# A change to a kernel

A Trainium2 kernel in raw Bass. Each change is traced through the code before it is run; then its result is given, and at the end why.

## The inputs

The reference program's inputs, by name, type and shape:

~~~text
x: float32 [128, 768]
src: int32 [2176]
dst: int32 [2176]
edge_attr_256: float32 [2176, 256]
L0_gnn_Wn: float32 [768, 768]
L0_gnn_bn: float32 [768]
L0_gnn_We: float32 [768, 256]
L0_gnn_be: float32 [768]
L0_gnn_W1: float32 [3, 768, 1536]
L0_gnn_b1: float32 [3, 768]
L0_gnn_ln_g: float32 [3, 768]
L0_gnn_ln_b: float32 [3, 768]
L0_gnn_W2: float32 [3, 768, 768]
L0_gnn_b2: float32 [3, 768]
L0_gnn_Wqkv: float32 [2304, 768]
L0_gnn_bqkv: float32 [2304]
L0_gnn_Wo: float32 [768, 768]
L0_gnn_bo: float32 [768]
L1_gnn_W: float32 [64, 64]
L1_gnn_attn_l: float32 [1, 12, 64]
L1_gnn_attn_r: float32 [1, 12, 64]
L1_gnn_W_res: float32 [64, 64]
L2_gnn_W1: float32 [768, 768]
L2_gnn_att_src1: float32 [768]
L2_gnn_att_dst1: float32 [768]
L2_gnn_b1: float32 [768]
L2_gnn_W2: float32 [768, 768]
L2_gnn_att_src2: float32 [768]
L2_gnn_att_dst2: float32 [768]
L2_gnn_b2: float32 [768]
L3_gnn_W1: float32 [768, 1024]
L3_gnn_a_src1: float32 [4, 256]
L3_gnn_a_dst1: float32 [4, 256]
L3_gnn_b1: float32 [1024]
L3_gnn_g1: float32 [1024]
L3_gnn_be1: float32 [1024]
L3_gnn_Wr1: float32 [768, 1024]
L3_gnn_br1: float32 [1024]
L3_gnn_W2: float32 [1024, 768]
L3_gnn_a_src2: float32 [1, 768]
L3_gnn_a_dst2: float32 [1, 768]
L3_gnn_b2: float32 [768]
L3_gnn_g2: float32 [768]
L3_gnn_be2: float32 [768]
L3_gnn_Wr2: float32 [1024, 768]
L3_gnn_br2: float32 [768]
~~~

## The kernel

This version passes the check below. Parts that the changes do not touch are left out, as marked.

~~~python
import concourse.bass as bass
from concourse import mybir
from contextlib import ExitStack
F32 = mybir.dt.float32
BF16 = mybir.dt.bfloat16
F32R = mybir.dt.float32r
I32 = mybir.dt.int32
ALU = mybir.AluOpType
ACT = mybir.ActivationFunctionType
AX = mybir.AxisListType
P = 128
D = 768
DE = 256
E = 2176
EC = E // P
KC = D // P
HALF = D // 2
HC = 3
LAYERS = 3
H0, DH = 8, 96
H1, O1 = 12, 64
H3, O3 = 4, 256
D3 = H3 * O3
K3 = D3 // P
SLOPE = 0.2
EPS = 1e-5
MASKED = -1e30
UNIT = 1536
REGION = 9
RING = 2 * REGION
U_WN, U_WE, U_LAYER, U_Q, U_K, U_V, U_WO, U_C1, U_C2 = 0, 3, 9, 36, 39, 42, 45, 48, 51
U_G1, U_R1, U_G2, U_R2, U_END = 54, 58, 62, 66, 70
PRELUDE = 4
EDGE_CUTS = [0, 6, 12, EC]
EDGE_PARTS = len(EDGE_CUTS) - 1
# ... lines 36 to 72 left out
ROW_LEN = [sum(n for _, n in g) for g in ROWS]
ROW_COLS = [n // P for n in ROW_LEN]
# ... lines 75 to 80 left out
COL_BE, COL_C1B, COL_G1G, COL_G1B, COL_LNG = 0, KC, 2 * KC, 2 * KC + K3, 2 * KC + 2 * K3
COL_LNB = COL_LNG + LAYERS * KC
COL_R1B = COL_LNB + LAYERS * KC
COLS = COL_R1B + K3
# ... lines 85 to 91 stand in the diff
def gnn_kernel(nc, x_in, src_in, dst_in, edge_in, stream_in, cols_in, rows_in, blk_in, blka_in, att_in, out):
    ctx = ExitStack()
    with ctx:
        def sb(name, shape, dt=F32):
            return ctx.enter_context(nc.sbuf_tensor(name, shape, dt))
        sems = {}
        def sem(name):
            if name not in sems:
                sems[name] = ctx.enter_context(nc.semaphore(name))
            return sems[name]
        def sb_under(name, shape, parts):
            with nc.sbuf_tensor(name, shape, F32) as whole:
                pass
            return whole, [sb(*p) for p in parts]
# ... lines 106 to 114 left out
        cols = sb("cols", [P, COLS])
        warm = sb("warm", [P, 512], BF16)
        ident = sb("ident", [P, P])
        identb = sb("identb", [P, P], BF16)
        onesf = sb("onesf", [P, P])
# ... lines 120 to 126 stand in the diff
        mask1 = sb("mask1", [P, 4, P], BF16)
        mask2 = sb("mask2", [P, 4, P], BF16)
        deg = sb("deg", [P, 1])
        degB = sb("degB", [P, P])
# ... lines 131 to 144 stand in the diff
        mhalf = sb("mhalf", [P, 1])
        rstd = sb("rstd", [P, 1])
        small = sb("small", [P, 64])
        bd = sb("bd", [P, 2 * P])
        blk = sb("blk", [P, 2 * O1])
        blka = sb("blka", [O1, 2 * O1 + 2 * H1])
        wlr = sb("wlr", [P, 2 * H1])
        RG = 2 * H1 * P + 4 * D + 4 * H0 * P - D
        with nc.sbuf_tensor("edge_parts", [P, EC * (2 * P + DE)], F32R) as edge_parts:
            pass
        region, (_, act_parts) = sb_under("region", [P, RG], [
            ("region_head", [P, RG - 6 * D], F32), ("act_parts", [P, 6 * D], F32R)])
        deep_high, deep_low = (act_parts[:, i * D3:(i + 1) * D3].rearrange("p (k n) -> p k n", k=K3) for i in (1, 2))
# ... lines 158 to 163 stand in the diff
        src_edge = edge_parts[:, EC * P:EC * (2 * P + DE)].rearrange("p (k n) -> p k n", k=EC)
        E0 = (REGION - 3) * UNIT
        features = ring[:, E0:E0 + EC * DE].rearrange("p (k n) -> p k n", k=EC)
        features_low = lows_r[:, E0:E0 + EC * DE].rearrange("p (k n) -> p k n", k=EC)
        assert EC * DE <= 3 * UNIT
# ... lines 169 to 179 left out
        e12 = part(A0, H1 * P).rearrange("p (h n) -> p h n", h=H1)
# ... lines 181 to 191 left out
        bank = [ctx.enter_context(nc.psum_tensor(f"bank{i}", [P, 512], F32)) for i in range(8)]
        A, T, G = bank[0:4], bank[4:6], bank[6:8]
        NB = [G[0], G[1], A[0], A[1]]
        hidden_banks = [A[0:2] if l % 2 == 0 else G for l in range(LAYERS)]
        spare_banks = [G if l % 2 == 0 else A[0:2] for l in range(LAYERS)]
# ... lines 197 to 201 left out
        def _(sp):
# ... lines 203 to 206 left out
            def load_edges(i):
                k = slice(EDGE_CUTS[i], EDGE_CUTS[i + 1])
                sp.dma_start(features[:, k, :], edge_in[:, k, :]).then_inc(sem(f"edges{i}_in"), 16)
            def load_vectors(name):
                at, n = ATT_AT[name]
                sp.dma_start(att[name], att_in[:, at:at + n].partition_broadcast(P)).then_inc(sem(name + "_att_in"), 16)
            sp.dma_start(x[:, :], x_in).then_inc(sem("x_in"), 16)
            load(0, place(0), 0)
            sp.dma_start(edge_idx[:, EC:2 * EC], dst_in).then_inc(sem("dst_in"), 16)
            sp.dma_start(edge_idx[:, 0:EC], src_in).then_inc(sem("src_in"), 16)
            sp.dma_start(rows_f, rows_in).then_inc(sem("rows_in"), 16)
# ... lines 218 to 220 left out
            sp.dma_start(blka[:, :], blka_in).then_inc(sem("blka_in"), 16)
            sp.dma_start(cols[:, :], cols_in).then_inc(sem("cols_in"), 16)
# ... lines 223 to 225 left out
            at = col = 0
            for g in range(2):
                sp.dma_start(scratch[:, at:at + ROW_LEN[g]].rearrange("j (p c) -> p j c", c=ROW_COLS[g]),
                             parts[:, :, col:col + ROW_COLS[g]]).then_inc(sem("row_scratch"), 16)
                at += ROW_LEN[g]
                col += ROW_COLS[g]
            for j in range(REGION):
                if j < PRELUDE:
                    sp.wait_ge(sem(f"weights{j}_in"), 16)
# ... lines 235 to 242 stand in the diff
                                     scratch[:, g * ROW_LEN[0]:g * ROW_LEN[0] + ROW_LEN[g]]
                                     ).then_inc(sem("rows_ready"), 16)
            sp.dma_start(blk[:, :], blk_in).then_inc(sem("blk_in"), 16)
            load_vectors("c1")
            def layer_read(l, j):
                sp.wait_ge(sem("hidden_read" if j < 6 else "update_read"),
# ... lines 249 to 254 left out
            def follow(u):
                j = u % REGION
                sp.wait_ge(sem(f"weights{j}_in"), 16 * (u // REGION - (0 if j < PRELUDE else 1)))
# ... lines 258 to 263 left out
            for u in range(U_C1, U_C2):
                sp.wait_ge(sem(f"weights{u % REGION}_in"), 16 * (U_Q // REGION + (1 if u % REGION < PRELUDE else 0)))
# ... lines 266 to 301 left out
        def _(pool):
# ... lines 303 to 305 left out
            pool.memset(onesf[:, :], 1.0).then_inc(sem("constants"), 1)
            pool.memset(ones3[:, :], 1.0).then_inc(sem("constants"), 1)
# ... lines 308 to 321 left out
            def subtract_high(l, j):
                u = slice(j * UNIT, (j + 1) * UNIT)
                pool.wait_ge(sem("weight_high"), REGION * l + (j + 1))
# ... lines 325 to 341 left out
        def _(pe):
            def keep_warm(bank_, n):
                for _ in range(n):
# ... lines 345 to 355 stand in the diff
            def products(u0, bank_, lhsT, chunks, half, w, ks, ready=None, stop=False):
                for k in ks:
                    b = (half * chunks + k) * w
# ... lines 359 to 379 left out
            def late_products(u0, bank_, parts_, chunks, half, w, passes=("high", "low"), ready=None, ks=None,
                              stop=False, after_rows=False):
                high, low = parts_
# ... lines 383 to 402 left out
            def late_project(u0, banks, parts_, done, row=None, at=0, ready=None, more=None):
                for half in range(2):
                    mm = late_products(u0, banks[half], parts_, KC, half, HALF, ready=ready if half == 0 else None,
                                       stop=row is None, after_rows=row is None)
                    if row is not None:
                        mm = add_row(banks[half], row, at + half * HALF, HALF)
# ... lines 409 to 414 stand in the diff
                        pe.wait_ge(sem("actT"), n + k // HC)
                return ready
            def transposes(src, banks, done, per=HC, n=KC):
                for c in range(n):
                    mm = pe.transpose(banks[c // per][:, (c % per) * P:(c % per + 1) * P],
# ... lines 420 to 442 stand in the diff
            pe.wait_ge(sem("ident"), 1)
# ... lines 444 to 465 stand in the diff
                    for k in range(2):
                        o = place(U_WE) + k * D + c * P
# ... lines 468 to 510 stand in the diff
            def low_products(bank_, b0, xs, ks):
                for k in ks:
                    _, low, _, ready = xs[k]
                    b = b0 + k * HALF
# ... lines 515 to 518 left out
            def after(*waits):
                def ready():
                    for name, value in waits:
# ... lines 522 to 528 stand in the diff
                        after(*([("agg_high", 2 * l + (1 + k // HC))] if k % HC == 0 else [])),
# ... lines 530 to 536 stand in the diff
                    first_rows(spare_banks[l], "b1", (l + 1) * D, HALF, stop=True)
                keep_warm(T[0], W_NORM - (5 if l + 1 < LAYERS else 3))
                for c in range(KC):
# ... lines 540 to 549 left out
                xs = [(hid_high[:, k, :], hid_low[:, k, :],
                       after(("hid_high", KC * l + (k + 1))),
                       after(("hid_low", 2 * l + (1 + k // HC)))) for k in range(KC)]
                for half in range(2):
                    high_products(l, A[2 + half], (2 * 2 * KC + half * KC) * HALF, xs).then_inc(sem("update_read"), 1)
                for part_ in range(2):
                    for half in range(2):
                        mm = low_products(A[2 + half], (2 * 2 * KC + half * KC) * HALF, xs,
# ... lines 558 to 564 stand in the diff
                layer(l)
            for half in range(2):
                if half == 1:
                    first_rows(A[0:2], "bqkv", 0, HALF)
                pe.wait_ge(sem("nodes"), 2 * LAYERS + half + 1)
                for c in range(HC):
                    cc = half * HC + c
                    mm = pe.transpose(T[half][:, c * P:(c + 1) * P], nodes[:, cc * P:(cc + 1) * P], ident[:, :])
                mm.then_inc(sem("actT_psum"), 1)
# ... lines 574 to 613 left out
            for half in range(2):
                pe.wait_ge(sem("attended"), half + 1)
                for c in range(HC):
                    cc = half * HC + c
# ... lines 618 to 621 left out
            def x_transposes(n):
                keep_warm(G[0], W_BLOCK)
                for half in range(2):
                    pe.wait_ge(sem("x_ready"), 2 * n + half + 1)
                    for c in range(HC):
                        cc = half * HC + c
                        mm = pe.transpose(T[half][:, c * P:(c + 1) * P], x[:, cc * P:(cc + 1) * P], ident[:, :])
                    mm.then_inc(sem("actT_psum"), 1)
# ... lines 630 to 633 left out
            pe.wait_ge(sem("masks"), 2)
# ... lines 635 to 758 left out
            late_products(U_G1, A[1], (act_high, act_low), KC, 1, 512, ["low"], stop=True).then_inc(sem("g1_proj"), 1)
# ... lines 760 to 790 left out
            def tail_products(which, ks=range(K3)):
                for k in ks:
                    b = (K3 + k) * HALF
                    u, at = U_R2 + b // UNIT, b % UNIT
                    wh, wl = high_place(u) + at, place(u) + at
                    if which == "low weights":
                        if (u, at) in TAIL_LOWS:
                            pe.wait_ge(sem("tail_low"), TAIL_LOWS.index((u, at)) + 1)
# ... lines 799 to 811 left out
            pe.matmul(A[2][:, 0:HALF], ident[:, :], x[:, 0:HALF], start=False, stop=True).then_inc(sem("r2_proj"), 1)
# ... lines 813 to 823 left out
            tail_products("low weights").then_inc(sem("r2_proj"), 1)
        @block.scalar
        def _(act):
            def copy_actT(n):
                for half in range(2):
                    act.wait_ge(sem("actT_psum"), n + half + 1)
                    act.copy(actT[:, half * HC:(half + 1) * HC, :].rearrange("p k n -> p (k n)"),
                             T[half][:, 0:HALF]).then_inc(sem("actT"), 1)
            def high_part(l, j):
# ... lines 833 to 866 stand in the diff
                for j in range(early):
                    high_part(l + 1, j)
                for dst, done in ((hid_high, "hid_high"), (hidT, "hid_full")):
# ... lines 870 to 877 left out
            act.wait_ge(sem("cols_in"), 16)
# ... lines 879 to 885 left out
            def late_high(u):
                act.wait_ge(sem(f"weights{u % REGION}_in"), 16 * (u // REGION + (1 if u % REGION < PRELUDE else 0)))
# ... lines 888 to 894 left out
            for half in range(2):
                act.wait_ge(sem("k_proj"), half + 1)
                act.copy(k_nat[:, half * HALF:(half + 1) * HALF], A[2 + half][:, 0:HALF]).then_inc(sem("k_nat"), 1)
# ... lines 898 to 1005 left out
            def pair_raw(p):
                act.wait_ge(sem("conv_logits"), CONV["g1"] + p + 1)
                for h in range(2):
                    ins = act.activation(e4[:, 2 * p + h, :], G[0][:, h * P:(h + 1) * P], ACT.Identity,
                                         bias=small[:, H3 + 2 * p + h:H3 + 2 * p + h + 1])
                ins.then_inc(sem("conv_raw"), 1)
            def pair_exponentials(p):
                act.wait_ge(sem("conv_max"), CONV["g1"] + p + 1)
                for h in range(2 * p, 2 * p + 2):
                    ins = act.activation(e4[:, h, :], e4[:, h, :], ACT.Exp, bias=small[:, 8 + h:9 + h])
# ... lines 1016 to 1032 left out
            for c in range(K3):
                if c % 2 == 0:
                    act.wait_ge(sem("g1_normT_psum"), c // 2 + 1)
                act.activation(hidT[:, c, :], NB[c // 2][:, (c % 2) * P:(c % 2 + 1) * P], ACT.Relu,
                               bias=cols[:, COL_G1B + c:COL_G1B + c + 1],
                               scale=cols[:, COL_G1G + c:COL_G1G + c + 1]).then_inc(sem("g1_relu"), 1)
# ... lines 1039 to 1047 left out
        def _(v):
            done = [0]
            def step(ins):
                done[0] = done[0] + 1
                ins.then_inc(sem("vector_step"), 1)
                v.wait_ge(sem("vector_step"), done[0])
            v.wait_ge(sem("iotas"), 2)
            v.tensor_scalar(ident[:, :], iota_i[:, 0:P], 0.0, None, ALU.is_equal).then_inc(sem("ident"), 1)
            step(v.tensor_copy(colf[:, :], iota_i[:, P:2 * P]))
            v.wait_ge(sem("rows_in"), 16)
            step(v.tensor_copy(parts[:, 0, :], rows_f[:, :]))
            step(v.tensor_tensor(rows_r[:, :], rows_f[:, :], parts[:, 0, :], ALU.subtract))
# ... lines 1060 to 1065 stand in the diff
            cb = colf[:, :].unsqueeze(1).broadcast_to([P, EC, P])
            v.tensor_tensor(dst_hot, edge_f[:, EC:2 * EC].unsqueeze(2).broadcast_to([P, EC, P]), cb,
# ... lines 1068 to 1075 stand in the diff
                v.tensor_tensor(lows_r[:, u], ring[:, u], highs_r[:, u].bitcast(F32), ALU.subtract
                                ).then_inc(sem("weight_low"), 1)
            def feature_low(i):
                k = slice(EDGE_CUTS[i], EDGE_CUTS[i + 1])
# ... lines 1080 to 1117 stand in the diff
            def row_stats(n):
                row_variance()
                v.wait_ge(sem("ln_rstd"), n + 1)
            def normalise(dst, src):
# ... lines 1122 to 1124 left out
            def half_of(t, half):
                return t[:, half * HC:(half + 1) * HC, :].rearrange("p k n -> p (k n)")
            def low_copies(n, banks, high, low, high_ready, done):
                for half in range(2):
# ... lines 1129 to 1153 stand in the diff
                                    half_of(agg_high, half).bitcast(F32), ALU.subtract).then_inc(sem("agg_low"), 1)
                for j in (3, 4, 5):
                    low_part(l, j)
                hb = hidden_banks[l]
                for half in range(2):
                    v.wait_ge(sem("hidden_proj"), 2 * l + (half + 1))
# ... lines 1160 to 1170 stand in the diff
                    v.tensor_tensor(half_of(hid_low, half), half_of(hidT, half),
                                    half_of(hid_high, half).bitcast(F32), ALU.subtract).then_inc(sem("hid_low"), 1)
                for half in range(2):
                    v.wait_ge(sem("update_proj"), 2 * l + (half + 1))
                    nh = nodes[:, half * HALF:(half + 1) * HALF]
                    v.tensor_tensor(nh, A[2 + half][:, 0:HALF], nh, ALU.add).then_inc(sem("nodes"), 1)
# ... lines 1177 to 1183 left out
            def weigh(name, u0, blocks=range(2 * KC)):
                v.wait_ge(sem(name + "_att_in"), 16)
                for b in blocks:
                    half, k = b // KC, b % KC
                    u = u0 + b * HALF // UNIT
                    if b * HALF % UNIT == 0 or b == blocks[0]:
                        v.wait_ge(sem(f"weights{u % REGION}_in"),
                                  16 * (u // REGION + (1 if u % REGION < PRELUDE else 0)))
                    at = place(u) + b * HALF % UNIT
# ... lines 1193 to 1202 left out
                v.tensor_tensor(watt[name][:, :, 0:DST + 1:DST].rearrange("p k i -> p i k"), wpart[:, :, 0, :],
                                wpart[:, :, 1, :], ALU.add).then_inc(sem(name + "_watt"), 1)
# ... lines 1205 to 1208 left out
            v.wait_ge(sem("nodes"), 2 * LAYERS + 2)
            step(v.tensor_tensor(x[:, :], x[:, :], nodes[:, :], ALU.add))
            v.wait_ge(sem("actT_psum"), 2 * LAYERS + 4)
            def scaled_q(half):
                v.wait_ge(sem("q_proj"), half + 1)
                v.tensor_scalar(q_nat[:, half * HALF:(half + 1) * HALF], A[half][:, 0:HALF], DH ** -0.5, None,
                                ALU.mult).then_inc(sem("q_nat"), 1)
# ... lines 1216 to 1230 left out
            for b in range(2):
# ... lines 1232 to 1234 left out
                v.tensor_tensor(prob[:, 4 * b:4 * b + 4, :], sc,
                                small[:, 16 + 4 * b:20 + 4 * b].unsqueeze(2).broadcast_to([P, 4, P]),
                                ALU.subtract).then_inc(sem("score_shift"), 1)
            for b in range(2):
# ... lines 1239 to 1244 stand in the diff
                for q in range(2):
                    v.tensor_copy(bd[q * O1:(q + 1) * O1, i * P + q * O1:i * P + (q + 1) * O1],
                                  blk[q * O1:(q + 1) * O1, i * O1:(i + 1) * O1]).then_inc(sem("bd"), 1)
            for b in range(2):
                v.wait_ge(sem("attn_psum"), b + 1)
                v.tensor_tensor(norm[:, b * HALF:(b + 1) * HALF].rearrange("p (h n) -> p h n", h=4),
                                A[b][:, 0:HALF].rearrange("p (h n) -> p h n", h=4),
                                small[:, 32 + 4 * b:36 + 4 * b].unsqueeze(2).broadcast_to([P, 4, DH]),
                                ALU.mult).then_inc(sem("attended"), 1)
# ... lines 1254 to 1270 left out
            def head_maximum(b):
                v.wait_ge(sem("b1_raw"), b + 1)
                step(leaky(e12[:, 4 * b:4 * b + 4, :]))
                v.tensor_reduce(small[:, 16 + 4 * b:20 + 4 * b], e12[:, 4 * b:4 * b + 4, :], AX.X, ALU.max,
                                negate=True).then_inc(sem("b1_max"), 1)
            def head_sums(b):
# ... lines 1277 to 1283 stand in the diff
                v.wait_ge(sem("vector_step"), done[0])
                step(v.tensor_scalar(dn, dn, 1e-16, None, ALU.max))
                v.reciprocal(dn, dn).then_inc(sem("b1_recip"), 1)
# ... lines 1287 to 1293 left out
            for h in range(8, H1):
                ins = v.tensor_scalar(e12[:, h, :], e12[:, h, :], small[:, 32 + h:33 + h], None, ALU.mult)
            ins.then_inc(sem("b1_last_alpha"), 1)
# ... lines 1297 to 1308 left out
            def attention(heads, name, guard, in_logits=(), in_exponentials=(), weighed_in_logits=(),
                          under_logits=None):
                if name in watt:
# ... lines 1312 to 1314 left out
                    ins = v.tensor_copy(pair_l[DST:DST + 1, :], G[1][DST:DST + 1, 0:P])
                elif heads == 1:
                    ins = v.tensor_scalar(diag4[:, 0, :], ident[:, :], small[:, 0:1], None, ALU.mult)
                else:
                    ins = v.tensor_tensor(diag4[:, :, :], ident[:, :].unsqueeze(1).broadcast_to([P, heads, P]),
# ... lines 1320 to 1334 left out
                for h in range(heads):
                    ins = v.tensor_tensor_reduce(e4[:, h, :], e4[:, h, :], cnt_self[:, :], 1.0, 0.0, ALU.mult,
# ... lines 1337 to 1343 left out
                for h in range(heads):
                    ins = v.tensor_scalar(e4[:, h, :], e4[:, h, :], small[:, 16 + h:17 + h], None, ALU.mult)
# ... lines 1346 to 1490 left out
    cols = np.concatenate([columns(a[n]) for n in ("L0_gnn_be", "L2_gnn_b1", "L3_gnn_g1", "L3_gnn_be1",
                                                   "L0_gnn_ln_g", "L0_gnn_ln_b", "L3_gnn_br1")], axis=1)
# ... lines 1493 to 1500 left out
    blka = np.concatenate([W, W, a["L1_gnn_attn_l"][0].T, a["L1_gnn_attn_r"][0].T], axis=1)
# ... lines 1502 to 1520 left out
~~~

## The check

Each version is built for the chip and then run in the instruction-level simulator with its race detector on. The run must end, and the outputs must be finite and agree with the reference within bounds. A version can fail by a data race, a semaphore race, a deadlock, NaN or inf, wrong values, a read of memory that it has not written, or a refusal by the build. The simulator fills memory that was never written with NaN and refuses most reads of bytes that still belong to an earlier tile.

## Change 1, to the kernel above

~~~diff
--- before.py
+++ after.py
@@ -85,7 +85,7 @@
 ATT_AT = {"c1": (0, 2 * D), "c2": (2 * D, 2 * D), "g1": (4 * D, 2 * D3), "g2": (4 * D + 2 * D3, 2 * D)}
 CONV = {"c1": 0, "c2": 1, "g1": 2, "g2": 4}
 CONV_H = {"c1": 0, "c2": 2, "g1": 4, "g2": 6}
-W_START, W_WEIGHTS, W_EDGES, W_ROWS, W_NORM, W_PROB, W_BLOCK, W_COPY, W_B1 = 6, 3, 3, 4, 10, 4, 12, 2, 6
+W_START, W_WEIGHTS, W_EDGES, W_COUNTS, W_NORM, W_PROB, W_BLOCK, W_COPY, W_B1 = 6, 3, 3, 2, 10, 4, 12, 2, 6
 DST = 32
 TERMS = {"c1": 1, "c2": 2}
 GAIN2_AT = 6 * D + 2 * D3
@@ -120,7 +120,8 @@
         edge_idx = sb("edge_idx", [P, 2 * EC], I32)
         edge_f = sb("edge_f", [P, 2 * EC])
         iota_i = sb("iota_i", [P, 2 * P], I32)
-        cnt = sb("cnt", [P, P])
+        graph_sum = sb("graph_sum", [P, P + DE])
+        cnt, edge_sum = graph_sum[:, 0:P], graph_sum[:, P:P + DE]
         cnt_self = sb("cnt_self", [P, P])
         cntT = sb("cntT", [P, P])
         mixT = sb("mixT", [P, P])
@@ -131,14 +132,14 @@
         x = sb("x", [P, D])
         nodes = sb("nodes", [P, D])
         actT = sb("actT", [P, KC, P])
-        hidT = sb("hidT", [P, K3, P])
-        norm = sb("norm", [P, D3])
-        edge_sum = norm[:, 0:DE]
-        edge_sumT = norm[:, DE:2 * DE].rearrange("p (k n) -> p k n", k=2)
-        h_nat = sb("h_nat", [P, D3])
+        hidT, (bias_high,) = sb_under("hidT", [P, K3, P], [("bias_high", [P, D3], F32R)])
+        norm, (first_high,) = sb_under("norm", [P, D3], [("first_high", [P, K3, P], F32R)])
+        h_nat, (bias_low, ones_r) = sb_under("h_nat", [P, D3], [("bias_low", [P, D], F32R), ("ones_r", [P, D3 - D], F32R)])
+        edge_sumT = hidT[:, KC:K3, :]
         pair = sb("pair", [P, 2, D])
         agg_full = pair[:, 0, :].rearrange("p (k n) -> p k n", k=KC)
         edge_term = pair[:, 1, :].rearrange("p (k n) -> p k n", k=KC)
+        node_bias = pair[0:1, 0, :]
         stats = sb("stats", [P, 12])
         mv = sb("mv", [P, 2])
         veps = sb("veps", [P, 1])
@@ -158,6 +159,7 @@
         assert 3 * D3 <= 4 * D
         agg_high, agg_low, hid_high, hid_low, act_high, act_low = (
             act_parts[:, i * D:(i + 1) * D].rearrange("p (k n) -> p k n", k=KC) for i in range(6))
+        act_highs = [act_high if l else first_high for l in range(LAYERS)]
         def part(at, n):
             return region[:, at:at + n]
         dst_hot = edge_parts[:, 0:EC * P].rearrange("p (k n) -> p k n", k=EC)
@@ -235,8 +237,9 @@
                 if j == REGION - 3:
                     sp.wait_ge(sem("edge_sums"), 1)
                 load(PRELUDE + j, j * UNIT, j)
-                if j == 0:
+                if j == 1:
                     load(3, place(3), 3)
+                if j == 2:
                     sp.wait_ge(sem("row_scratch"), 32)
                     for g in range(2):
                         sp.dma_start(row3[ROW_BASE[g]:ROW_BASE[g] + 3, 0:ROW_LEN[g]],
@@ -345,11 +348,11 @@
                     pe.matmul(bank_[:, :], warm[:, 0:P], warm[:, :], start=True, stop=True)
             def arrived(u, j):
                 pe.wait_ge(sem(f"weights{j}_in"), 16 * (u // REGION + (1 if j < PRELUDE else 0)))
-            def add_row(dst, name, at, n, start=False, stop=True):
+            def add_row(dst, name, at, n, start=False, stop=True, open_group=False):
                 g, off = ROW_AT[name]
                 b = ROW_BASE[g]
                 return pe.matmul(dst[:, 0:n], ones3[b:b + 3, :], row3[b:b + 3, bass.ds(at + off, n)],
-                                 start=start, stop=stop)
+                                 start=start, stop=stop, skip_group_check=open_group)
             def first_rows(banks, name, at, w, stop=False):
                 for half in range(2):
                     add_row(banks[half], name, at + half * w, w, start=True, stop=stop)
@@ -409,6 +412,12 @@
                     mm.then_inc(sem(done), 1)
                     if more is not None:
                         more(half)
+            def node_bias_row(half):
+                pe.wait_ge(sem("bias_low"), 1)
+                w = slice(half * HALF, (half + 1) * HALF)
+                pe.matmul(A[half][:, 0:HALF], ones_r[0:1, 0:P], bias_high[0:1, w], start=False, stop=False)
+                pe.matmul(A[half][:, 0:HALF], ones_r[0:1, 0:P], bias_low[0:1, w], start=False, stop=True
+                          ).then_inc(sem("node_proj"), 1)
             def halves_of_actT(n):
                 def ready(k):
                     if k % HC == 0:
@@ -420,23 +429,29 @@
                                       src[:, c * P:(c + 1) * P], ident[:, :])
                     if c % per == per - 1:
                         mm.then_inc(sem(done), 1)
-            def edge_counts():
-                for k in range(EC):
-                    mm = pe.matmul(G[0][:, 0:P], dst_hot[:, k, :], src_edge[:, k, 0:P], start=(k == 0), stop=True,
-                                   skip_group_check=True)
-                mm.then_inc(sem("cnt_psum"), 1)
-            def edge_sums(i, low=False):
+            def graph_sums(i):
+                pe.wait_ge(sem("features_high"), i + 1)
                 for k in range(EDGE_CUTS[i], EDGE_CUTS[i + 1]):
-                    mm = pe.matmul(A[2][:, 0:DE], dst_hot[:, k, :],
-                                   features_low[:, k, :] if low else src_edge[:, k, P:P + DE],
-                                   start=(k == 0 and not low), stop=True, skip_group_check=True)
-                return mm
-            def edge_highs(i):
-                pe.wait_ge(sem("features_high"), i + 1)
-                edge_sums(i)
+                    pe.matmul(A[2][:, 0:P + DE], dst_hot[:, k, :], src_edge[:, k, :], start=(k == 0), stop=True,
+                              skip_group_check=True)
             def edge_lows(i):
                 pe.wait_ge(sem("features_low"), i + 1)
-                return edge_sums(i, low=True)
+                for k in range(EDGE_CUTS[i], EDGE_CUTS[i + 1]):
+                    mm = pe.matmul(A[2][:, P:P + DE], dst_hot[:, k, :], features_low[:, k, :], start=False, stop=True,
+                                   skip_group_check=True)
+                return mm
+            def node_transposes(half, l):
+                pe.wait_ge(sem("nodes"), 2 * l + (half + 1))
+                for c in range(HC):
+                    cc = half * HC + c
+                    mm = pe.transpose(T[half][:, c * P:(c + 1) * P], nodes[:, cc * P:(cc + 1) * P], ident[:, :])
+                mm.then_inc(sem("actT_psum"), 1)
+            def node_mix(half, l):
+                for c in range(HC):
+                    cc = half * HC + c
+                    mm = pe.matmul(spare_banks[l][half][:, c * P:(c + 1) * P], nodes[:, cc * P:(cc + 1) * P],
+                                   mixT[:, :], start=True, stop=True)
+                mm.then_inc(sem("agg_psum"), 1)
             pe.wait_ge(sem("warm"), 1)
             keep_warm(A[3], W_START)
             pe.wait_ge(sem("x_in"), 16)
@@ -444,22 +459,18 @@
             transposes(x, T, "actT_psum")
             keep_warm(A[3], W_WEIGHTS)
             pe.wait_ge(sem("constants"), 2)
+            pe.wait_ge(sem("ones_r"), 1)
             for half in range(2):
                 products(U_WN, A[half], actT, KC, half, HALF, range(KC), None if half else halves_of_actT(1))
+                node_bias_row(half)
+            node_transposes(0, 0)
             pe.wait_ge(sem("one_hots"), 2)
-            edge_counts()
-            edge_highs(0)
-            edge_highs(1)
+            graph_sums(0)
+            node_transposes(1, 0)
+            graph_sums(1)
             edge_lows(0)
-            pe.wait_ge(sem("cnt"), 1)
-            pe.transpose(G[1][:, 0:P], cnt[:, :], ident[:, :]).then_inc(sem("graph_T"), 1)
             edge_lows(1)
-            edge_highs(2)
-            pe.wait_ge(sem("cntT"), 1)
-            pe.matmul(A[3][:, 0:P], onesf[:, :], cntT[:, :], start=True, stop=True)
-            pe.wait_ge(sem("blka_in"), 16)
-            pe.matmul(A[3][:, P:P + 2 * H1], blka[:, 0:P], blka[:, P:P + 2 * H1], start=True, stop=True
-                      ).then_inc(sem("wlr_psum"), 1)
+            graph_sums(2)
             edge_lows(2).then_inc(sem("edge_sums"), 1)
             def edge_projection(cs):
                 for c in cs:
@@ -468,43 +479,38 @@
                         mm = pe.matmul(A[2 + c // HC][:, (c % HC) * P:(c % HC + 1) * P], ring[:, o:o + P],
                                        edge_sumT[:, k, :], start=(k == 0), stop=(k == 1))
                 mm.then_inc(sem("edge_proj"), 1)
-            keep_warm(T[0], W_EDGES)
+            keep_warm(A[3], W_EDGES)
             pe.wait_ge(sem("edge_sum"), 1)
-            pe.transpose(G[1][:, 0:P], edge_sum[:, 0:P], ident[:, :])
-            pe.transpose(G[1][:, P:2 * P], edge_sum[:, P:2 * P], ident[:, :]).then_inc(sem("graph_T"), 1)
-            keep_warm(T[0], W_EDGES)
+            pe.transpose(G[1][:, 0:P], cnt, ident[:, :]).then_inc(sem("graph_T"), 1)
+            pe.transpose(G[0][:, 0:P], edge_sum[:, 0:P], ident[:, :])
+            pe.transpose(G[0][:, P:2 * P], edge_sum[:, P:2 * P], ident[:, :]).then_inc(sem("graph_T"), 1)
+            keep_warm(A[3], W_COUNTS)
+            pe.wait_ge(sem("blka_in"), 16)
+            pe.wait_ge(sem("cntT"), 1)
+            pe.matmul(A[3][:, 0:P], onesf[:, :], cntT[:, :], start=True, stop=True)
+            pe.matmul(A[3][:, P:P + 2 * H1], blka[:, 0:P], blka[:, P:P + 2 * H1], start=True, stop=True
+                      ).then_inc(sem("wlr_psum"), 1)
             pe.wait_ge(sem("edge_sumT"), 1)
+            arrived(U_WE, U_WE)
+            edge_projection(range(HC))
+            pe.wait_ge(sem("mixT"), 1)
+            for half in range(2):
+                node_mix(half, 0)
             pe.wait_ge(sem("degB"), 1)
             pe.wait_ge(sem("wlr"), 1)
-            arrived(U_WE, U_WE)
-            edge_projection(range(HC))
-            keep_warm(T[0], W_ROWS)
-            pe.wait_ge(sem("rows_ready"), 32)
-            for half in range(2):
-                add_row(A[half], "bn", half * HALF, HALF).then_inc(sem("node_proj"), 1)
             edge_projection(range(HC, KC))
             def fronts(l):
                 for half in range(2):
-                    pe.wait_ge(sem("nodes"), 2 * l + (half + 1))
-                    for c in range(HC):
-                        cc = half * HC + c
-                        mm = pe.transpose(T[half][:, c * P:(c + 1) * P], nodes[:, cc * P:(cc + 1) * P], ident[:, :])
-                    mm.then_inc(sem("actT_psum"), 1)
-                    for c in range(HC):
-                        cc = half * HC + c
-                        mm = pe.matmul(spare_banks[l][half][:, c * P:(c + 1) * P], nodes[:, cc * P:(cc + 1) * P],
-                                       mixT[:, :], start=True, stop=True)
-                    mm.then_inc(sem("agg_psum"), 1)
-            pe.wait_ge(sem("mixT"), 1)
-            fronts(0)
-            def high_products(l, bank_, b0, xs):
+                    node_transposes(half, l)
+                    node_mix(half, l)
+            def high_products(l, bank_, b0, xs, opens=False):
                 for k, (high, _, ready, _) in enumerate(xs):
                     b = b0 + k * HALF
                     ready()
                     if b % UNIT == 0 or k == 0:
                         layer_unit(l, b // UNIT)
                     pe.matmul(bank_[:, 0:HALF], high, highs_r[:, b:b + HALF],
-                              start=False, stop=True, skip_group_check=True)
+                              start=opens and k == 0, stop=True, skip_group_check=True)
                     mm = pe.matmul(bank_[:, 0:HALF], high, lows_r[:, b:b + HALF],
                                    start=False, stop=True, skip_group_check=True)
                 return mm
@@ -522,7 +528,7 @@
                         pe.wait_ge(sem(name), value)
                 return ready
             def layer(l):
-                xs = [(act_high[:, k, :], act_low[:, k, :],
+                xs = [(act_highs[l][:, k, :], act_low[:, k, :],
                        after(*([("act_high", 2 * l + (1 + k // HC))] if k % HC == 0 else [])),
                        after(*([("act_low", 2 * l + (1 + k // HC))] if k % HC == 0 else []))) for k in range(KC)]
                 xs += [(agg_high[:, k, :], agg_low[:, k, :],
@@ -530,7 +536,10 @@
                         after(*([("agg_low", 2 * l + (1 + k // HC))] if k % HC == 0 else []))) for k in range(KC)]
                 for half in range(2):
                     b0 = half * 2 * KC * HALF
-                    high_products(l, hidden_banks[l][half], b0, xs).then_inc(sem("hidden_read"), 1)
+                    high_products(l, hidden_banks[l][half], b0, xs, opens=l == 0).then_inc(sem("hidden_read"), 1)
+                    if l == 0:
+                        pe.wait_ge(sem("rows_ready"), 32)
+                        add_row(hidden_banks[l][half], "b1", half * HALF, HALF, open_group=True)
                     low_products(hidden_banks[l][half], b0, xs, range(2 * KC)).then_inc(sem("hidden_proj"), 1)
                 first_rows(A[2:4], "b2", l * D, HALF, stop=True)
                 if l + 1 < LAYERS:
@@ -558,7 +567,6 @@
                                           range(part_ * HC, (part_ + 1) * HC))
                         if part_ == 1:
                             mm.then_inc(sem("update_proj"), 1)
-            first_rows(hidden_banks[0], "b1", 0, HALF, stop=True)
             layer(0)
             for l in range(1, LAYERS):
                 fronts(l)
@@ -833,34 +841,62 @@
                 act.wait_ge(sem(f"weights{j}_in"), 16 * l + (32 if j < PRELUDE else 16))
                 u = slice(j * UNIT, (j + 1) * UNIT)
                 act.copy(highs_r[:, u], ring[:, u]).then_inc(sem("weight_high"), 1)
+            for a in range(2):
+                n = ROW_COLS[0]
+                full = D // n
+                act.dma_start(node_bias[:, 0:full * n] if a == 0 else node_bias[:, full * n:D],
+                              rows_in[0:full, 0:n] if a == 0 else rows_in[full:full + 1, 0:D - full * n]
+                              ).then_inc(sem("node_bias_in"), 16)
+            act.wait_ge(sem("constants"), 1)
+            act.copy(ones_r[:, 0:P], onesf[:, :]).then_inc(sem("ones_r"), 1)
             copy_actT(0)
-            for i in range(EDGE_PARTS):
+            act.wait_ge(sem("node_bias_in"), 32)
+            act.copy(bias_high[0:1, 0:D], node_bias).then_inc(sem("bias_high"), 1)
+            def feature_high(i):
                 k = slice(EDGE_CUTS[i], EDGE_CUTS[i + 1])
                 act.wait_ge(sem(f"edges{i}_in"), 16)
                 act.copy(src_edge[:, k, P:P + DE], features[:, k, :]).then_inc(sem("features_high"), 1)
+            def copy_nodes(half):
+                act.wait_ge(sem("node_proj"), half + 1)
+                act.copy(nodes[:, half * HALF:(half + 1) * HALF], A[half][:, 0:HALF]).then_inc(sem("nodes"), 1)
+            def node_high(l, half):
+                s = slice(half * HC, (half + 1) * HC)
+                act.wait_ge(sem("actT_psum"), 2 * l + (3 + half))
+                act.copy(act_highs[l][:, s, :].rearrange("p k n -> p (k n)"), T[half][:, 0:HALF]
+                         ).then_inc(sem("act_high"), 1)
+            def aggregate_high(l, half):
+                s = slice(half * HC, (half + 1) * HC)
+                act.wait_ge(sem("agg_full"), 2 * l + (half + 1))
+                act.copy(agg_high[:, s, :].rearrange("p k n -> p (k n)"),
+                         agg_full[:, s, :].rearrange("p k n -> p (k n)")).then_inc(sem("agg_high"), 1)
+            copy_nodes(0)
+            feature_high(0)
+            feature_high(1)
+            copy_nodes(1)
+            node_high(0, 0)
+            feature_high(2)
+            node_high(0, 1)
             high_part(0, 0)
+            act.wait_ge(sem("edge_sums"), 1)
+            act.copy(graph_sum[:, :], A[2][:, 0:P + DE]).then_inc(sem("edge_sum"), 1)
+            high_part(0, 1)
+            act.wait_ge(sem("graph_T"), 2)
+            act.copy(edge_sumT.rearrange("p k n -> p (k n)"), G[0][:, 0:2 * P]).then_inc(sem("edge_sumT"), 1)
             act.wait_ge(sem("wlr_psum"), 1)
             act.copy(degB[:, :], A[3][:, 0:P]).then_inc(sem("degB"), 1)
             act.copy(wlr[:, :], A[3][:, P:P + 2 * H1]).then_inc(sem("wlr"), 1)
-            act.wait_ge(sem("edge_sums"), 1)
-            act.copy(edge_sum[:, :], A[2][:, 0:DE]).then_inc(sem("edge_sum"), 1)
-            act.wait_ge(sem("graph_T"), 2)
-            act.copy(edge_sumT[:, :, :].rearrange("p k n -> p (k n)"), G[1][:, 0:2 * P]
-                     ).then_inc(sem("edge_sumT"), 1)
-            high_part(0, 1)
-            high_part(0, 2)
             def layer(l):
-                for half in range(2):
-                    s = slice(half * HC, (half + 1) * HC)
-                    act.wait_ge(sem("actT_psum"), 2 * l + (3 + half))
-                    act.copy(act_high[:, s, :].rearrange("p k n -> p (k n)"), T[half][:, 0:HALF]
-                             ).then_inc(sem("act_high"), 1)
-                for half in range(2):
-                    s = slice(half * HC, (half + 1) * HC)
-                    act.wait_ge(sem("agg_full"), 2 * l + (half + 1))
-                    act.copy(agg_high[:, s, :].rearrange("p k n -> p (k n)"),
-                             agg_full[:, s, :].rearrange("p k n -> p (k n)")).then_inc(sem("agg_high"), 1)
-                for j in range(3, REGION):
+                if l == 0:
+                    high_part(l, 2)
+                    aggregate_high(l, 0)
+                    high_part(l, 3)
+                    aggregate_high(l, 1)
+                else:
+                    for half in range(2):
+                        node_high(l, half)
+                    for half in range(2):
+                        aggregate_high(l, half)
+                for j in range(3 if l else 4, REGION):
                     high_part(l, j)
                 act.wait_ge(sem("hidden_proj"), 2 * l + 1)
                 early = 1 if l == 0 else 3
@@ -1060,6 +1096,9 @@
             step(v.tensor_copy(parts[:, 1, :], rows_r[:, :]))
             step(v.tensor_tensor(rows_f[:, :], rows_r[:, :], parts[:, 1, :], ALU.subtract))
             v.tensor_copy(parts[:, 2, :], rows_f[:, :]).then_inc(sem("row_parts"), 1)
+            v.wait_ge(sem("bias_high"), 1)
+            v.tensor_tensor(bias_low[0:1, :], node_bias, bias_high[0:1, 0:D].bitcast(F32), ALU.subtract
+                            ).then_inc(sem("bias_low"), 1)
             v.wait_ge(sem("src_in"), 16)
             v.wait_ge(sem("dst_in"), 16)
             step(v.tensor_copy(edge_f[:, :], edge_idx[:, :]))
@@ -1068,8 +1107,6 @@
                             ALU.is_equal).then_inc(sem("one_hots"), 1)
             v.tensor_tensor(src_edge[:, :, 0:P], edge_f[:, 0:EC].unsqueeze(2).broadcast_to([P, EC, P]), cb,
                             ALU.is_equal).then_inc(sem("one_hots"), 1)
-            v.wait_ge(sem("ident"), 1)
-            v.tensor_copy(identb[:, :], ident[:, :]).then_inc(sem("identb"), 1)
             def low_part(l, j):
                 v.wait_ge(sem("weight_high"), REGION * l + (j + 1))
                 u = slice(j * UNIT, (j + 1) * UNIT)
@@ -1080,38 +1117,6 @@
                 v.wait_ge(sem("features_high"), i + 1)
                 v.tensor_tensor(features_low[:, k, :], features[:, k, :], src_edge[:, k, P:P + DE].bitcast(F32),
                                 ALU.subtract).then_inc(sem("features_low"), 1)
-            def copy_nodes(half):
-                v.wait_ge(sem("node_proj"), half + 1)
-                v.tensor_copy(nodes[:, half * HALF:(half + 1) * HALF], A[half][:, 0:HALF]).then_inc(sem("nodes"), 1)
-            feature_low(0)
-            v.wait_ge(sem("cnt_psum"), 1)
-            v.tensor_copy(cnt[:, :], G[0][:, 0:P]).then_inc(sem("cnt"), 1)
-            feature_low(1)
-            v.wait_ge(sem("cnt"), 1)
-            step(v.tensor_reduce(deg[:, :], cnt[:, :], AX.X, ALU.add))
-            v.wait_ge(sem("graph_T"), 1)
-            v.tensor_copy(cntT[:, :], G[1][:, 0:P]).then_inc(sem("cntT"), 1)
-            v.wait_ge(sem("cntT"), 1)
-            feature_low(2)
-            v.scalar_tensor_tensor(mixT[:, :], ident[:, :], deg[:, 0:1], cntT[:, :], ALU.mult, ALU.add
-                                   ).then_inc(sem("mixT"), 1)
-            step(v.tensor_tensor(cnt_self[:, :], cnt[:, :], ident[:, :], ALU.add))
-            for m, edges in ((mask1, cnt), (mask2, cnt_self)):
-                v.tensor_scalar(m[:, :, :], edges[:, :].unsqueeze(1).broadcast_to([P, 4, P]), 0.5, MASKED,
-                                ALU.is_lt, ALU.mult).then_inc(sem("masks"), 1)
-            low_part(0, 0)
-            copy_nodes(0)
-            copy_nodes(1)
-            v.wait_ge(sem("cols_in"), 16)
-            v.wait_ge(sem("degB"), 1)
-            for c in range(KC):
-                if c % HC == 0:
-                    v.wait_ge(sem("edge_proj"), c // HC + 1)
-                ins = v.scalar_tensor_tensor(edge_term[:, c, :], degB[:, :], cols[:, COL_BE + c:COL_BE + c + 1],
-                                             A[2 + c // HC][:, (c % HC) * P:(c % HC + 1) * P], ALU.mult, ALU.add)
-                if c % HC == HC - 1:
-                    ins.then_inc(sem("edge_term"), 1)
-            low_part(0, 1)
             def row_variance():
                 step(v.bn_aggr(mv[:, :], stats[:, :]))
                 v.tensor_scalar(veps[:, :], mv[:, 1:2], EPS, None, ALU.add).then_inc(sem("ln_var"), 1)
@@ -1129,25 +1134,52 @@
                     v.wait_ge(sem(high_ready), n + half + 1)
                     v.tensor_tensor(half_of(low, half), banks[half][:, 0:HALF], half_of(high, half).bitcast(F32),
                                     ALU.subtract).then_inc(sem(done), 1)
+            def add_edges(l, half):
+                v.wait_ge(sem("edge_term"), half + 1)
+                v.wait_ge(sem("agg_psum"), 2 * l + (half + 1))
+                v.tensor_tensor(half_of(agg_full, half), spare_banks[l][half][:, 0:HALF],
+                                half_of(edge_term, half), ALU.add).then_inc(sem("agg_full"), 1)
+            def node_low(l, half):
+                v.wait_ge(sem("act_high"), 2 * l + (1 + half))
+                v.tensor_tensor(half_of(act_low, half), T[half][:, 0:HALF],
+                                half_of(act_highs[l], half).bitcast(F32),
+                                ALU.subtract).then_inc(sem("act_low"), 1)
+            def edge_terms(half):
+                v.wait_ge(sem("edge_proj"), half + 1)
+                for c in range(half * HC, (half + 1) * HC):
+                    ins = v.scalar_tensor_tensor(edge_term[:, c, :], degB[:, :], cols[:, COL_BE + c:COL_BE + c + 1],
+                                                 A[2 + half][:, (c % HC) * P:(c % HC + 1) * P], ALU.mult, ALU.add)
+                ins.then_inc(sem("edge_term"), 1)
+            feature_low(0)
+            feature_low(1)
+            v.wait_ge(sem("one_hots"), 2)
+            node_low(0, 0)
+            feature_low(2)
+            node_low(0, 1)
+            low_part(0, 0)
+            v.wait_ge(sem("edge_sum"), 1)
+            step(v.tensor_reduce(deg[:, :], cnt, AX.X, ALU.add))
+            v.wait_ge(sem("graph_T"), 1)
+            v.tensor_copy(cntT[:, :], G[1][:, 0:P]).then_inc(sem("cntT"), 1)
+            v.wait_ge(sem("cntT"), 1)
+            v.scalar_tensor_tensor(mixT[:, :], ident[:, :], deg[:, 0:1], cntT[:, :], ALU.mult, ALU.add
+                                   ).then_inc(sem("mixT"), 1)
+            low_part(0, 1)
+            v.wait_ge(sem("cols_in"), 16)
+            v.wait_ge(sem("degB"), 1)
             def layer(l):
-                def add_edges(half):
-                    v.wait_ge(sem("edge_term"), half + 1)
-                    v.wait_ge(sem("agg_psum"), 2 * l + (half + 1))
-                    v.tensor_tensor(half_of(agg_full, half), spare_banks[l][half][:, 0:HALF],
-                                    half_of(edge_term, half), ALU.add).then_inc(sem("agg_full"), 1)
-                def node_low(half):
-                    v.wait_ge(sem("act_high"), 2 * l + (1 + half))
-                    v.tensor_tensor(half_of(act_low, half), T[half][:, 0:HALF],
-                                    half_of(act_high, half).bitcast(F32),
-                                    ALU.subtract).then_inc(sem("act_low"), 1)
-                node_low(0)
-                add_edges(0)
-                if l > 0:
+                if l == 0:
+                    edge_terms(0)
+                    add_edges(l, 0)
+                    low_part(l, 2)
+                    edge_terms(1)
+                    add_edges(l, 1)
+                else:
+                    node_low(l, 0)
+                    add_edges(l, 0)
                     low_part(l, 1)
-                add_edges(1)
-                node_low(1)
-                if l == 0:
-                    low_part(l, 2)
+                    add_edges(l, 1)
+                    node_low(l, 1)
                 for half in range(2):
                     v.wait_ge(sem("agg_high"), 2 * l + (half + 1))
                     v.tensor_tensor(half_of(agg_low, half), half_of(agg_full, half),
@@ -1160,11 +1192,14 @@
                     step(v.bn_stats(stats[:, 6 * half:6 * half + 6], hb[half][:, 0:HALF]))
                     if half == 0:
                         low_part(l, 6)
-                        low_part(l, 7)
+                        if l > 0:
+                            low_part(l, 7)
                 row_stats(l)
                 for a, b in ((0, P), (P, HALF), (HALF, D)):
                     normalise(norm[:, a:b], hb[a // HALF][:, a % HALF:a % HALF + b - a]
                               ).then_inc(sem("hidden_norm"), 1)
+                if l == 0:
+                    low_part(l, 7)
                 low_part(l + 1, 0)
                 for half in range(2):
                     v.wait_ge(sem("hid_full"), KC * l + HC * (half + 1))
@@ -1239,6 +1274,11 @@
                 v.wait_ge(sem("prob"), b + 1)
                 step(v.tensor_reduce(small[:, 24 + 4 * b:28 + 4 * b], prob[:, 4 * b:4 * b + 4, :], AX.X, ALU.add))
             step(v.reciprocal(small[:, 32:40], small[:, 24:32]))
+            v.tensor_copy(identb[:, :], ident[:, :]).then_inc(sem("identb"), 1)
+            step(v.tensor_tensor(cnt_self[:, :], cnt, ident[:, :], ALU.add))
+            for m, edges in ((mask1, cnt), (mask2, cnt_self[:, :])):
+                v.tensor_scalar(m[:, :, :], edges.unsqueeze(1).broadcast_to([P, 4, P]), 0.5, MASKED,
+                                ALU.is_lt, ALU.mult).then_inc(sem("masks"), 1)
             v.wait_ge(sem("blk_in"), 16)
             v.wait_ge(sem("bd_zero"), 1)
             for i in range(2):
@@ -1277,7 +1317,7 @@
                 v.wait_ge(sem("b1_exp"), b + 1)
                 dn = small[:, 32 + 4 * b:36 + 4 * b]
                 for h in range(4 * b, 4 * b + 4):
-                    ins = v.tensor_tensor_reduce(e12[:, h, :], e12[:, h, :], cnt[:, :], 1.0, 0.0, ALU.mult, ALU.add,
+                    ins = v.tensor_tensor_reduce(e12[:, h, :], e12[:, h, :], cnt, 1.0, 0.0, ALU.mult, ALU.add,
                                                  small[:, 32 + h:33 + h])
                     done[0] += 1
                     ins.then_inc(sem("vector_step"), 1)
~~~

### Trace

1. Hunks in order.
- Constants: `W_ROWS` becomes `W_COUNTS`.
- SBUF: `graph_sum` [P, 384] holds `cnt` and `edge_sum`. `bias_high` lies under `hidT`, `first_high` under `norm`, and `bias_low` with `ones_r` under `h_nat`. `edge_sumT` moves to `hidT[:, KC:K3, :]`. `node_bias` is row 0 of `pair`.
- Layer 0 takes its high activations from `first_high`.
- SP: `load(3, ...)` moves to j=1 and the row reload to j=2.
- PE: the node bias becomes two matmuls. Counts and features share A[2]. Transposes of `nodes` come early and `node_mix` is split off. The b1 row is added inside an open group.
- ACT: two bias DMAs, `ones_r`, `bias_high`, `copy_nodes`, a new order of copies.
- VectorE: `bias_low`, a new prelude order, `low_part(0, 7)` later; `identb`, `cnt_self` and the masks later.

2. Do the new views fit? `hidT` is 1024 floats, as is `bias_high`; `h_nat` is 768 + 256. `bias_high` uses columns 0:768, while `edge_sumT` starts at KC*P = 768, so the two are disjoint. Net growth is 256 floats, 1 KiB per partition. The full sum cannot be formed from the printed lines.

3. Why does layer 0 avoid `act_high`? `edge_parts` spans 17*512 = 8704 floats. `RG` is 9472, so `act_parts` begins at 4864; `act_high` covers 7936:8704 and `act_low` starts at 8704. `act_low` may therefore be written while edge sums run; `act_high` may not, and `first_high` stands outside. `agg_high` does overlap `edge_parts`, but its write waits on `agg_full`, which follows `agg_psum`, issued after PE waited on the graph results. That overlap is ordered.

4. Node bias. ACT issues two DMAs of 16 each and waits for 32, the full count that the Trainium skill requires for landed data. The destination is [1, full*n] and the source [full, n], equal in element count; the printed lines do not show the builder objecting to that. The column packing of `rows_in` and `ROW_AT` are left out. `ones_r` waits for `constants` 1, which the `onesf` memset supplies: each core performs the `ones3` memset after `onesf`, so the first increment belongs to `onesf`. ACT writes `bias_high`, VectorE waits for it and writes `bias_low`, and PE waits `bias_low` and `ones_r`. The matmuls have K=1, N=384 and extend the group opened by `products`. `pair` becomes `agg_full` only much later on VectorE.

5. T banks and `actT_psum`. The x transposes give 2, and PE products wait `actT` 1 and 2, so T is free. `node_transposes(0, 0)` raises the count to 3 and half 1 to 4; `node_high(0, half)` waits 3 + half. `node_low` waits `act_high`. The warm-up matmuls of the prelude move from T[0] to A[3], so live T data is not overwritten. `keep_warm(T[0], ...)` in the layer follows low products that waited `act_low` 2.

6. A[2]. The k=0 matmul starts with columns 0:384, k=1..16 accumulate, and the low terms add only to 128:384. A start clears the bank's bits, and only one occurs here. ACT copies after `edge_sums`; PE rewrites A[2] after `edge_sum`.

7. G and A[3]. `cnt` goes to G[1], `graph_T` 1; the edge transposes go to G[0], `graph_T` 2. `node_mix(0, 0)` needs `edge_sumT` and `mixT`, after ACT read G[0] and VectorE read G[1]. A[3] holds degrees and `wlr`; `edge_projection(range(HC, KC))` waits `degB` and `wlr`. Each G and A[3] reuse is preceded by a wait on its reader.

8. Hidden group. A[0:2] is read by `copy_nodes`; PE waited `nodes` 1 and 2 before layer 0. `opens=l == 0` gives start on k=0 only, then `add_row(..., start=False)`. The update groups still open through `first_rows(A[2:4], "b2", ...)`, after `agg_high` 2, hence after both `edge_terms`. The bias is added exactly once.

9. Deadlock? PE: products, `nodes` 1, `features_high` 1, `nodes` 2, lows, `features_high` 3. ACT: `copy_nodes(0)`, features 0 and 1, `copy_nodes(1)`, `node_high(0, 0)`, feature 2, `node_high(0, 1)`. VectorE: lows 0 and 1, `node_low(0, 0)`, low 2. Each wait is fed earlier on its producer. VectorE reaches `mixT` before waiting `degB`; PE needs `mixT` before sending the second `edge_proj`. In layer 0 VectorE waits `agg_psum` 1, then `weight_high` 3, then `edge_proj` 2; ACT does unit 2 first. SP issues unit 3 at j=1, waits for it at j=3, and waits `edge_sums` only at j=6, after the rows. No cycle appears.

10. A removed wait: `v.wait_ge(sem("ident"), 1)`. Does `mixT` now read `ident` on the same engine without ordering? The skill warns that program order alone does not make a VectorE read after write safe. PE waits `ident` before the x transposes, ACT copies those before `bias_high`, and VectorE waits `bias_high`. That chain carries completion of `ident`.

11. Early weight work. `low_part(0, 0)` follows `act_high` 2, thus PE's node products. `high_part(0, 3)` now precedes `agg_full` 2 and so may run before the second half of `edge_projection` has read `place(3)`. If `highs_r` unit 3 shared those bytes this would race. The definitions of `place` and `highs_r` are left out. In the earlier code `high_part(0, 0)` has no printed order after the products that read `place(0)`; this speaks against a unit-for-unit overlay without proving it.

12. Late masks. `cnt_self` is stepped before mask 2, and PE waits `masks` 2 after x transposes. `identb` now follows the attention sums. `graph_sum` has no later printed writer. `norm` is overwritten only after `hidden_proj`, so `first_high` has been read by then. Moving `low_part(0, 7)` keeps the `weight_low` order.

13. No printed line yields a fault. The riskiest new access is VectorE's read of `ident` for `mixT`, closed by `v.wait_ge(sem("bias_high"), 1)`; what remains open is the unseen placement of the weights against `high_part(0, 3)`, and the DMA of unequal shapes. The forecast is a pass.

Verdict before the run: it passes the check (chance of passing: 68 in 100).

### Result

The version passed the check. It also gave the right result on a Trainium2 chip.

## Why change 1 passed

A near version read memory that it had not written, or went out of bounds:

~~~text
RuntimeError: Attempt to read data for sbuf tensor first_high (id: 34) accessed memory that's potentially conflicting with
  - hidT (line 103, 
~~~

From that version to this one:

~~~diff
--- before.py
+++ after.py
@@ -133,7 +133,7 @@
         nodes = sb("nodes", [P, D])
         actT = sb("actT", [P, KC, P])
-        hidT, (bias_high,) = sb_under("hidT", [P, K3, P], [("bias_high", [P, D], F32R)])
-        norm, (first_high,) = sb_under("norm", [P, D3], [("first_high", [P, KC, P], F32R)])
-        h_nat, (bias_low, ones_r) = sb_under("h_nat", [P, D3], [("bias_low", [P, D], F32R), ("ones_r", [P, P], F32R)])
+        hidT, (bias_high,) = sb_under("hidT", [P, K3, P], [("bias_high", [P, D3], F32R)])
+        norm, (first_high,) = sb_under("norm", [P, D3], [("first_high", [P, K3, P], F32R)])
+        h_nat, (bias_low, ones_r) = sb_under("h_nat", [P, D3], [("bias_low", [P, D], F32R), ("ones_r", [P, D3 - D], F32R)])
         edge_sumT = hidT[:, KC:K3, :]
         pair = sb("pair", [P, 2, D])
@@ -416,6 +416,6 @@
                 pe.wait_ge(sem("bias_low"), 1)
                 w = slice(half * HALF, (half + 1) * HALF)
-                pe.matmul(A[half][:, 0:HALF], ones_r[0:1, :], bias_high[0:1, w], start=False, stop=False)
-                pe.matmul(A[half][:, 0:HALF], ones_r[0:1, :], bias_low[0:1, w], start=False, stop=True
+                pe.matmul(A[half][:, 0:HALF], ones_r[0:1, 0:P], bias_high[0:1, w], start=False, stop=False)
+                pe.matmul(A[half][:, 0:HALF], ones_r[0:1, 0:P], bias_low[0:1, w], start=False, stop=True
                           ).then_inc(sem("node_proj"), 1)
             def halves_of_actT(n):
@@ -849,8 +849,8 @@
                               ).then_inc(sem("node_bias_in"), 16)
             act.wait_ge(sem("constants"), 1)
-            act.copy(ones_r[:, :], onesf[:, :]).then_inc(sem("ones_r"), 1)
+            act.copy(ones_r[:, 0:P], onesf[:, :]).then_inc(sem("ones_r"), 1)
             copy_actT(0)
             act.wait_ge(sem("node_bias_in"), 32)
-            act.copy(bias_high[0:1, :], node_bias).then_inc(sem("bias_high"), 1)
+            act.copy(bias_high[0:1, 0:D], node_bias).then_inc(sem("bias_high"), 1)
             def feature_high(i):
                 k = slice(EDGE_CUTS[i], EDGE_CUTS[i + 1])
@@ -1098,5 +1098,5 @@
             v.tensor_copy(parts[:, 2, :], rows_f[:, :]).then_inc(sem("row_parts"), 1)
             v.wait_ge(sem("bias_high"), 1)
-            v.tensor_tensor(bias_low[0:1, :], node_bias, bias_high[0:1, :].bitcast(F32), ALU.subtract
+            v.tensor_tensor(bias_low[0:1, :], node_bias, bias_high[0:1, 0:D].bitcast(F32), ALU.subtract
                             ).then_inc(sem("bias_low"), 1)
             v.wait_ge(sem("src_in"), 16)
~~~

The risk lies in `sb_under`. It allocates `whole`, releases it on leaving the `with`, and then allocates the parts through `sb`. Nothing in it reserves bytes that the parts do not cover, so later tensors can take the rest of `whole`.

In the near version `bias_high` was [P, D], 768 floats, under a `hidT` of 1024. The message shows `first_high` meeting `hidT`, which fits the next allocation starting at float 768. `norm` and `first_high` then began exactly at `hidT[:, KC:K3, :]`, which is `edge_sumT`.

ACT writes chunks 0 to 2 of `first_high` in `node_high(0, 0)`, and later copies G[0] into the 256 floats of `edge_sumT`, over chunks 0 and 1. The read refused is likely PE's in `layer(0)`: VectorE's `node_low(0, 0)` comes before `feature_low(2)`, hence before `edge_sums` and that copy.

The passing line `("bias_high", [P, D3], F32R)` fills all 1024 floats. `first_high` at [P, K3, P] and `ones_r` at D3 - D likewise fill `norm` and `h_nat`. The rule, parts as long as the whole, comes from the code and the message.

The trace in hindsight. The forecast was right, though the decisive point was only half argued. Step 2 recounts correctly: `bias_high` is 1024 floats, and 768 + 256 fill `h_nat`. It treats this as a question of fit, never says that a shorter part exposes the tail of `hidT` to the next tensor, and omits `first_high` under `norm`, also 1024.

Step 13 misplaces the risk in "The riskiest new access is VectorE's read of `ident`": that read is ordered, as step 10 shows, while the near run failed on `first_high` against `hidT`, a placement that step 13 does not name.

Step 11 and the builder remark in step 4 rested on code that is not printed. The pass settles, for this version, that the build accepts the bias DMA and that `high_part(0, 3)` causes no failure.

To carry over. Where a helper frees a whole tensor and reallocates parts in its place, sum the parts against the whole. If they fall short, find which live view of the whole lies in the uncovered tail and which tensor is allocated next.
